# A change to a kernel

A Trainium2 kernel in raw Bass. Each change is traced through the code before it is run; then its result is given, and at the end why.

## The inputs

From the reference program:

~~~python
kernel_name = 'mk_xattn_ffn_d4_seqx_r8_10d64e'
~~~

The reference program's inputs, by name, type and shape:

~~~text
x: float32 [4, 256, 256]
ctx_1024: float32 [4, 256, 128]
fside_BxSx2_0: float32 [4, 256, 2]
L0_xattn_in_proj_w: float32 [256, 128]
L0_xattn_conv_w: float32 [256, 1, 4]
L0_xattn_conv_b: float32 [256]
L0_xattn_x_proj_w: float32 [40, 256]
L0_xattn_dt_proj_w: float32 [256, 8]
L0_xattn_dt_proj_b: float32 [256]
L0_xattn_A_log: float32 [256, 16]
L0_xattn_D: float32 [256]
L0_ffn_gate_w: float32 [8, 256]
L0_ffn_w1: float32 [8, 128, 256]
L0_ffn_w2: float32 [8, 256, 128]
L0_ffn_w3: float32 [8, 128, 256]
L0_ffn_sw1: float32 [128, 256]
L0_ffn_sw2: float32 [256, 128]
L0_ffn_sw3: float32 [128, 256]
L1_xattn_Wq: float32 [256, 256]
L1_xattn_Wkv: float32 [128, 512]
L1_xattn_Wout: float32 [256, 256]
L1_xattn_bout: float32 [256]
L1_ffn_w_fc: float32 [1024, 256]
L1_ffn_w_proj: float32 [256, 1024]
L2_xattn_Wq: float32 [128, 128]
L2_xattn_bq: float32 [128]
L2_xattn_Wk: float32 [128, 128]
L2_xattn_bk: float32 [128]
L2_ffn_norm1_w: float32 [256]
L2_ffn_norm2_w: float32 [256]
L2_ffn_wq: float32 [256, 2048]
L2_ffn_wk: float32 [256, 512]
L2_ffn_wv: float32 [256, 512]
L2_ffn_wo: float32 [2048, 256]
L2_ffn_gate_w: float32 [256, 8]
L2_ffn_w1: float32 [8, 256, 512]
L2_ffn_w3: float32 [8, 256, 512]
L2_ffn_w2: float32 [8, 512, 256]
L3_xattn_Wq: float32 [256, 2048]
L3_xattn_Wk: float32 [128, 2048]
L3_xattn_Wv: float32 [128, 2048]
L3_xattn_Wo: float32 [2048, 256]
L3_xattn_gq: float32 [128]
L3_xattn_gk: float32 [128]
L3_ffn_gate_w: float32 [64, 256]
L3_ffn_mask_up_w: float32 [8, 256, 8]
L3_ffn_gate_proj_w: float32 [8, 176, 256]
L3_ffn_up_proj_w: float32 [8, 176, 256]
L3_ffn_down_proj_w: float32 [8, 256, 176]
L3_ffn_inv_map: int32 [8, 8]
~~~

## The kernel

This version passes the check below. Parts that the changes do not touch are left out, as marked.

~~~python
from contextlib import ExitStack
import concourse.bass as bass
import numpy as np
from concourse import mybir
ALU = mybir.AluOpType
ACT = mybir.ActivationFunctionType
AX = mybir.AxisListType
F32 = mybir.dt.float32
BF16 = mybir.dt.bfloat16
I32 = mybir.dt.int32
U32 = mybir.dt.uint32
P = 128
B, S, D, C = 4, 256, 256, 128
TOK = B * S
NT = TOK // P
KD = D // P
HALF = 512
# ... lines 18 to 22 left out
        self.eng, self.sem, self.base, self.n = eng, sem, 0, 0
# ... lines 24 to 27 left out
    def enter(self, turn, per_turn):
        self.outer, self.per_turn = self.base + self.n, per_turn
        self.base, self.n = turn * per_turn + self.outer, 0
    def leave(self, turns):
        assert self.n == self.per_turn, (self.n, self.per_turn)
        self.base, self.n = self.outer + turns * self.per_turn, 0
# ... lines 34 to 37 left out
        numbers = [x.num for x in self.block]
        self.numbers = range(min(numbers), max(numbers) + 1)
# ... lines 40 to 54 left out
class Room:
    def __init__(self, tensor, size):
        self.tensor, self.size, self.at = tensor, size, 0
    def take(self, *shape, dt=F32, rows=P):
        n = int(np.prod(shape))
        words = n if dt in (F32, I32, U32) else (n + 1) // 2
        a = self.tensor[0:rows, self.at:self.at + words]
        self.at += words
        assert self.at <= self.size, (self.at, self.size)
        if dt != F32:
            a = a.bitcast(dt)
        names = " ".join(f"d{i}" for i in range(len(shape)))
        if len(shape) == 1:
            return a
        return a.rearrange(f"p ({names}) -> p {names}", **{f"d{i}": shape[i] for i in range(1, len(shape))})
def rsqrt_steps(dve, step, out, v, t1, t2, eps, src=None):
    step(dve.tensor_scalar(v, v if src is None else src, eps, None, ALU.add))
    step(dve.tensor_scalar(out.bitcast(I32), v.bitcast(I32), -0.5, float(0x5F3759DF), ALU.mult, ALU.add))
    for _ in range(3):
# ... lines 74 to 82 left out
    for _ in range(1):
# ... lines 84 to 102 left out
    def tensor(pe):
        pe.wait_ge(s["ident"], 3)
    def gpsimd(pool):
        pool.memset(g.ident, 0.0).then_inc(s["ident"], 1)
        pool.wait_ge(s["ident"], 1)
        pool.affine_select(out=g.ident, in_=g.ident, compare_op=ALU.not_equal, fill=1.0, base=0,
                           pattern=[[-1, P]], channel_multiplier=1).then_inc(s["ident"], 1)
        pool.wait_ge(s["ident"], 2)
        pool.tensor_copy(g.identb, g.ident).then_inc(s["ident"], 1)
        pool.memset(g.before, 0.0).then_inc(s["before"], 1)
        pool.wait_ge(s["before"], 1)
        for i in range(1, 8):
            pool.memset(g.before[:, i, 0:i], 1.0).then_inc(s["before"], 1)
    return dict(sync=sync, gpsimd=gpsimd, tensor=tensor)
# ... lines 117 to 120 left out
            eng.wait_ge(g.sem["layer_done"], count)
# ... lines 122 to 124 left out
    def gpsimd(pool):
        pool.sem_clear(s.numbers)
        pool.sem_inc(s["recycled"], 1)
# ... lines 128 to 134 left out
        step = g.dve_steps
# ... lines 136 to 155 left out
    def tensor(pe):
        for bank in range(4):
            kt, t0 = bank // 2, 4 * (bank % 2)
            pe.wait_ge(s["norm_ready"], NT * n + t0 + 4)
            for t in range(4):
                ins = pe.transpose(g.bank(bank)[:, t * P:(t + 1) * P], dst[:, t0 + t, kt * P:(kt + 1) * P], g.ident)
            ins.then_inc(s["xt_psum"], 1)
    def scalar(act):
        for bank in range(4):
# ... lines 165 to 175 left out
    g.xt_done = 4 * g.n_xt
    return [dict(vector=vector, tensor=tensor, scalar=scalar)]
def mamba(g):
# ... lines 179 to 181 left out
    ra.at = 0
    g.roomB.at = 0
# ... lines 184 to 191 left out
    zeros = rb.take(HALF, dt=BF16)
    xpad = ra.take(E2, B, S + TAPS - 1)
    u, dt, dtu, y = (ra.take(E2, TOK) for _ in range(4))
    e, th = ra.take(E2, TOK), ra.take(E2, TOK)
# ... lines 196 to 200 left out
    A = ra.take(E2 * NS)
# ... lines 202 to 292 left out
        act.activation(y_flat, x_flat, ACT.Tanh, scale=0.5).then_inc(s["m_thz"], 1)
# ... lines 294 to 298 left out
        act.activation(e, e, ACT.Exp, scale=-1.0).then_inc(s["m_e"], 1)
# ... lines 300 to 314 left out
        step = g.dve_steps
# ... lines 316 to 393 left out
            dve.tensor_tensor(xs, xs, g.bank(b), ALU.add).then_inc(s["layer_done"], 1)
    def gpsimd(pool):
        pool.memset(zeros, 0.0).then_inc(s["m_zeros"], 1)
        pool.wait_ge(s["m_zeros"], 1)
        for r in range(3):
            pool.tensor_copy(sel[32 * r:32 * r + 32], g.ident[32 * r:32 * r + 32, 32 * r:32 * r + 32]
                             .unsqueeze(2).to_broadcast([2 * NS, 2 * NS, P])).then_inc(s["m_sel"], 1)
            pool.wait_ge(s["m_sel"], r + 1)
        with pool.Fori(0, NS) as n:
            pool.wait_ge(s["m_scanned"], n * 2 + 4)
            pool.wait_ge(s["m_c_copied"], n + 1)
            pool.wait_ge(s["m_added1"], n + 1)
            pool.tensor_tensor(hC[:, 1, :], h[:, 1, :], c_all, ALU.mult).then_inc(s["m_hc1"], 1)
# ... lines 407 to 409 left out
        dict(tensor=tensor, scalar=scalar, vector=vector)]
def router(g, s, pre, w_gate, r, scores, early=lambda pe: None):
    E = 8
# ... lines 413 to 444 left out
        step = g.dve_steps
        logits = g.ps[:, 3 * HALF:3 * HALF + NT * E]
        t3 = lambda a: a.rearrange("p (t e) -> p t e", e=E)
        pair = [P, NT, E, E]
# ... lines 449 to 456 left out
        other, own = t3(r.sc).unsqueeze(2).to_broadcast(pair), t3(r.sc).unsqueeze(3).to_broadcast(pair)
# ... lines 458 to 475 left out
def router_room(g, room, n_cb):
    r = Bundle()
    r.sc, r.a, r.b, r.rank = (room.take(NT * 8) for _ in range(4))
    r.c = room.take(NT, 8)
    r.eq, r.gt = room.take(NT, 8, 8), room.take(NT, 8, 8)
    r.m = room.take(NT)
    r.cb = room.take(n_cb, TOK)
    return r
def ffn0(g):
    s, d = g.sem, g.d
    E, HID = 9, P
    room = g.roomA
    room.at = 0
    r = router_room(g, room, E)
    gc, uc, th, tt, hT = (room.take(2, HALF) for _ in range(5))
    wroom = g.roomB
    wroom.at = g.weights_at
    w_gate = wroom.take(KD, 8)
# ... lines 494 to 498 left out
        for kt in range(KD):
            sp.dma_start(w_up[:, kt], d["f0_up"][:, kt]).then_inc(s["f0_weights"], 16)
        sp.dma_start(w_down, d["f0_down"]).then_inc(s["f0_weights"], 16)
    def up(pe, half, e):
        q = (half * E + e) % 2
        pe.wait_ge(s["f0_read"], half * E + e + 1)
        for w in range(2):
            for kt in range(KD):
                ins = pe.matmul(g.bank(4 + 2 * q + w), w_up[:, kt, e, w * HID:(w + 1) * HID],
                                g.XT[:, kt, half * HALF:(half + 1) * HALF], start=(kt == 0), stop=(kt == KD - 1))
        ins.then_inc(s["f0_up_psum"], 1)
    def tensor(pe):
        def down(half, e):
            pe.wait_ge(s["f0_h"], half * E + e + 1)
            for t in range(4):
                ins = pe.matmul(g.bank(t, D), hT[:, (half * E + e) % 2, t * P:(t + 1) * P], w_down[:, e, :],
                                start=(e == 0), stop=(e == E - 1))
            ins.then_inc(s["f0_down"], 1)
        pe.wait_ge(s["f0_cb"], 16)
        for half in range(2):
            for e in range(E):
                if e + 1 < E:
                    up(pe, half, e + 1)
                elif half == 0:
                    up(pe, 1, 0)
                if e == 0:
                    pe.wait_ge(s["f0_sum_free"], half + 1)
                down(half, e)
    def scalar(act):
        for half in range(2):
# ... lines 529 to 533 left out
        step = g.dve_steps
# ... lines 535 to 538 left out
        for half in range(2):
# ... lines 540 to 554 left out
            dve.tensor_tensor(x4, x4, sums, ALU.add).then_inc(s["layer_done"], 1)
# ... lines 556 to 559 left out
    def credits(dve):
        dve.sem_inc(s["f0_read"], 2)
    base = g.done_count
    g.done_count += 2
    head = norm(g)
    r.xt_done = g.xt_done
    ranked = router(g, s, "f0_", w_gate, r, "sigmoid", early=lambda pe: up(pe, 0, 0))
    return [dict(sync=sync, vector=credits)] + head + [dict(tensor=weights_in)] + ranked + [
        dict(tensor=tensor, scalar=scalar, vector=vector)]
def attn1(g):
    s, d = g.sem, g.d
    H, HD, SLOT, PARTS, ROWS = 32, 8, 64, 6, 51
    HP = H // 2
    Q_SLOTS, K_SLOTS = (4, 2, 5), (5, 1, 4)
    room = g.roomA
    room.at = 0
# ... lines 576 to 584 left out
    w.at = g.weights_at
# ... lines 586 to 608 left out
    def tensor(pe):
# ... lines 610 to 631 left out
        def turn(t, D, A):
# ... lines 633 to 693 left out
            if D:
                pe.wait_ge(s["a1_ot"], t + 1)
                for qt in range(2):
                    for grp in range(H // 4):
                        at = 4 * HALF + (qt * (H // 4) + grp) * P
# ... lines 699 to 712 left out
        for bank in range(4):
# ... lines 714 to 724 left out
    def scalar(act):
# ... lines 726 to 728 left out
        for u in range(2 * NT + 1):
            if u < 2 * NT:
                i, which = u // 2, u % 2
                first = (Q_SLOTS, K_SLOTS)[which][0] * HD
# ... lines 733 to 737 left out
            if u:
# ... lines 739 to 743 left out
                first = (Q_SLOTS, K_SLOTS)[which][0] * HD
# ... lines 745 to 752 left out
        def turn(t, D, A):
# ... lines 754 to 763 left out
            for hp in range(HP):
# ... lines 765 to 767 left out
                if D:
                    act.wait_ge(s["a1_tsc"], t * HP + hp + 1)
                    act.wait_ge(s["a1_pv"], t * HP + hp + 1)
                    act.activation(PT[:, hp % 2].rearrange("p m k q -> p (m k q)"), g.ps[:, 2 * HALF:4 * HALF], ACT.Exp,
                                   scale=float(HD) ** -0.5).then_inc(s["a1_exp"], 1)
# ... lines 773 to 782 left out
        for bank in range(4):
            act.wait_ge(s["a1_at_psum"], bank + 1)
            act.copy(g.XT[:, bank // 2, (bank % 2) * HALF:(bank % 2 + 1) * HALF], g.bank(bank)).then_inc(s["a1_at"], 1)
    def gpsimd(pool):
        pool.memset(V[:, :, :, HD:], 1.0).then_inc(s["a1_ones"], 1)
        pool.memset(aug[0][:, :, :, PARTS * HD:], 0.0).then_inc(s["a1_ones"], 1)
        pool.memset(aug[1][:, :, :, PARTS * HD:], 1.0).then_inc(s["a1_ones"], 1)
        for u in range(2 * NT):
            a = aug[u % 2][:, u // 2]
            c = (Q_SLOTS, K_SLOTS)[u % 2][1] * HD
            pool.wait_ge(s["a1_aug"], u + 1)
            pool.tensor_copy(a[:, :, 3 * HD:4 * HD], a[:, :, c:c + HD]).then_inc(s["a1_dup2"], 1)
        pool.wait_ge(s["f1_wmax"], 1)
        pool.partition_all_reduce(f1.allmax[:, 1:3], f1.amax[:, 1:3], P, bass.bass_isa.ReduceOp.max).then_inc(s["f1_allmax"], 1)
    def vector(dve):
        step = g.dve_steps
# ... lines 799 to 809 left out
        flat = lambda a: a.rearrange("p i a b c -> p (i a b c)")
# ... lines 811 to 820 left out
        for u in range(2 * NT + 2):
# ... lines 822 to 830 left out
            if 1 <= u < 2 * NT + 1:
                v = u - 1
                i, which = v // 2, v % 2
                first = (Q_SLOTS, K_SLOTS)[which][0] * HD
# ... lines 835 to 853 left out
        def turn(t, D, A):
# ... lines 855 to 901 left out
        for k in range(4):
            xs = g.X[:, 2 * k:2 * k + 2, :]
            dve.wait_ge(s["a1_out"], k + 1)
            step(dve.tensor_tensor(xs, xs, g.bank(4 + k).rearrange("p (i d) -> p i d", d=D), ALU.add))
            dve.tensor_tensor(xs, xs, bias.unsqueeze(1).to_broadcast([P, 2, D]), ALU.add).then_inc(s["layer_done"], 1)
    head = norm(g)
    xt_done = g.xt_done
    g.done_count += 4
    return [dict(sync=sync, gpsimd=gpsimd)] + head + [dict(tensor=tensor, scalar=scalar, vector=vector)]
def ffn1(g):
    s = g.sem
    F = 4 * D // P
    f1 = g.f1
    amax, allmax, scale, inv = f1.amax, f1.allmax, f1.scale, f1.inv
    room = g.roomA
    room.at = 0
    hT = room.take(F, TOK)
# ... lines 919 to 924 left out
    hm, prod = room.take(1), room.take(2)
    flat = lambda a: a.rearrange("p a b -> p (a b)")
    def gpsimd(pool):
        pool.wait_ge(s["f1_amax"], 1)
        pool.partition_all_reduce(allmax[:, 0:1], amax[:, 0:1], P, bass.bass_isa.ReduceOp.max).then_inc(s["f1_allmax"], 1)
        pool.wait_ge(s["f1_hm"], 1)
        pool.partition_all_reduce(allmax[:, 3:4], hm, P, bass.bass_isa.ReduceOp.max).then_inc(s["f1_allmax"], 1)
        with pool.Fori(0, F // 4) as it:
            for q in range(4):
                pool.wait_ge(s["f1_magnitude"], it * 4 + q + 1)
                pool.tensor_tensor(tmp1[:, q], tmp1[:, q], tmp2[:, q], ALU.add).then_inc(s["f1_added"], 1)
    def tensor(pe):
        pe.wait_ge(s["f1_x8"], 1)
        for bank in range(2):
# ... lines 939 to 960 left out
    def scalar(act):
        for kt in range(KD):
# ... lines 963 to 966 left out
        with act.Fori(0, F // 2) as it:
            for q in range(2):
                f = it * 2 + q
                act.wait_ge(s["f1_h_psum"], f + 1)
                act.activation(hT[:, bass.ds(f, 1), :].rearrange("p f t -> p (f t)"),
                               g.ps[:, (4 + 2 * q) * HALF:(6 + 2 * q) * HALF], ACT.Relu, scale=prod[:, 0:1]).then_inc(s["f1_relu"], 1)
        act.wait_ge(s["f1_prod"], 2)
        with act.Fori(0, F // 4) as it:
            for q in range(4):
# ... lines 976 to 980 left out
                act.activation(tmp1[:, q], tmp1[:, q], ACT.Copy, scale=inv[:, 3:4]).then_inc(s["f1_scaled"], 1)
    def vector(dve):
        step = g.dve_steps
        dve.tensor_reduce(amax[:, 0:1], flat(g.XN), AX.X, ALU.max, apply_absolute_value=True).then_inc(s["f1_amax"], 1)
# ... lines 985 to 988 left out
        quantise(dve, step, flat(x8), flat(g.XN), inv[:, 0:1], t1, t2).then_inc(s["f1_x8"], 1)
        dve.wait_ge(s["f1_x8"], 1)
        dve.tensor_tensor(prod[:, 0:1], scale[:, 0:1], scale[:, 1:2], ALU.mult).then_inc(s["f1_prod"], 1)
# ... lines 992 to 995 left out
        dve.tensor_reduce(hm, hmax, AX.X, ALU.max).then_inc(s["f1_hm"], 1)
# ... lines 997 to 1025 left out
        dve.wait_ge(s["f1_h8"], F)
        dve.sem_inc(s["f1_sum"], 2)
        with dve.Fori(0, NT // 2) as it:
            for q in range(2):
# ... lines 1030 to 1032 left out
                dve.scalar_tensor_tensor(xi, g.bank(q, D), prod[:, 1:2], xi, ALU.mult, ALU.add).then_inc(s["f1_sum"], 1)
        dve.wait_ge(s["f1_sum"], NT + 2)
        dve.sem_inc(s["layer_done"], 1)
    g.done_count += 1
    return norm(g, transposed=False) + [
        dict(gpsimd=gpsimd, tensor=tensor, scalar=scalar, vector=vector)]
def attn2(g):
    s, d = g.sem, g.d
    room = g.roomA
    room.at = 0
# ... lines 1043 to 1047 left out
    w.at = g.weights_at
# ... lines 1049 to 1053 left out
    def tensor(pe):
        pe.wait_ge(s["a2_weights"], 32)
        for k in range(4):
            pe.matmul(g.bank(4 + k), w_qk[:, k // 2, :], g.CT[:, (k % 2) * HALF:(k % 2 + 1) * HALF],
                      start=True, stop=True).then_inc(s["a2_qk_psum"], 1)
    def tensor2(pe):
        pe.wait_ge(s["xt_ready"], xt_done)
# ... lines 1061 to 1069 left out
        for b in range(B):
# ... lines 1071 to 1080 left out
            for lt in range(2):
                i = 2 * b + lt
                bank = 4 + 2 * (b % 2) + lt
                if b >= 2:
                    pe.wait_ge(s["layer_done"], base + i - 3)
# ... lines 1086 to 1102 left out
    def vector(dve):
        step = g.dve_steps
# ... lines 1105 to 1109 left out
        def finish(b):
# ... lines 1111 to 1114 left out
            for lt in range(2):
                i = 2 * b + lt
                dve.wait_ge(s["a2_out"], i + 1)
                dve.tensor_tensor(g.X[:, i, :], g.X[:, i, :], g.bank(4 + 2 * (b % 2) + lt, S), ALU.add).then_inc(s["layer_done"], 1)
        for b in range(B):
            for t in range(2):
                i = 2 * b + t
                dve.wait_ge(s["a2_energy"], i + 1)
                dve.tensor_reduce(top[:, i:i + 1], g.bank(t, S), AX.X, ALU.max, negate=True).then_inc(s["a2_top"], 1)
# ... lines 1124 to 1126 left out
    base = g.done_count
    g.done_count += NT
    head = norm(g)
    xt_done = g.xt_done
    return [dict(sync=sync, tensor=tensor, scalar=scalar)] + head + [dict(tensor=tensor2, scalar=scalar2, vector=vector)]
ATTN3_WORDS = KD * 4 * P + 2 * KD * P + 4 * D
def attn3(g):
    s, d = g.sem, g.d
    KV, HQ, HD = 4, 4, P
    SCALE = float(HD) ** -0.5
    NU = HQ * B
    room = g.roomA
    room.at = 0
    g.XR = room.take(NT, D)
    qT, kT, V = room.take(HQ, TOK), room.take(TOK), room.take(NT, P)
    OT = room.take(HQ, TOK)
    Pn, PT = room.take(3, 3 * P), room.take(2, 3 * P)
    cos, sin = room.take(S), room.take(S)
    ra, rb = room.take(2, TOK), room.take(2, TOK)
    gain, mask = g.late.take(2), room.take(P, dt=BF16)
    top, total, inv = room.take(3, 2), room.take(3, 2), room.take(3, 2)
    slots = g.late.take(2, ATTN3_WORDS)
    def parts(q):
        w, at = slots[:, q], 0
        out = []
        for n, shape in ((KD * HQ * P, dict(k=KD)), (KD * P, dict(k=KD)), (KD * P, dict(k=KD)), (HQ * D, dict(k=HQ))):
            out.append(w[:, at:at + n].rearrange("p (k n) -> p k n", **shape))
            at += n
        return out
    def sync(sp):
        for a, name in ((gain, "a3_gain"), (cos, "a3_cos"), (sin, "a3_sin")):
            sp.dma_start(a, d[name]).then_inc(s["a3_small"], 16)
        with sp.Fori(0, KV // 2) as it:
            for q in range(2):
                sp.wait_ge(s["a3_turn"], it * 2 + q + 1)
                sp.dma_start(slots[:, q], d["a3_w"][bass.ds(it * 2 + q, 1), :, :].rearrange("a p n -> (a p) n"))\
                  .then_inc(s[f"a3_w{q}"], 16)
    def gpsimd(pool):
        pool.memset(mask, -1e30).then_inc(s["a3_mask"], 1)
        pool.wait_ge(s["a3_mask"], 1)
        pool.affine_select(out=mask, in_=mask, compare_op=ALU.is_gt, fill=0.0, base=0,
                           pattern=[[1, P]], channel_multiplier=-1).then_inc(s["a3_mask"], 1)
        with pool.Fori(0, KV) as kv:
            for r in range(5):
                dst = kT if r == 0 else qT[:, r - 1, :]
                pool.wait_ge(s["a3_turned"], kv * 5 + r + 1)
                pool.tensor_tensor(dst, ra[:, r % 2], rb[:, r % 2], ALU.add).then_inc(s["a3_rope"], 1)
    def tensor(pe):
        pe.wait_ge(s["a3_mask"], 2)
        pe.wait_ge(s["xt_ready"], xt_done)
        with pe.Fori(0, KV // 2) as it:
            for q in range(2):
# ... lines 1179 to 1201 left out
                def scores(u):
# ... lines 1203 to 1211 left out
                    pe.matmul(bank[:, 2 * P:3 * P], g.identb, mask, start=False, stop=True).then_inc(s["a3_scores"], 1)
                def turn(u):
                    pe.wait_ge(s["a3_prob"], kv * NU + u + 1)
                    if u:
                        pe.wait_ge(s["a3_pt"], kv * NU + u)
                    for k in range(3):
                        ins = pe.transpose(g.bank(3)[:, k * P:(k + 1) * P], Pn[:, u % 3, k * P:(k + 1) * P], g.ident)
                    ins.then_inc(s["a3_tr"], 1)
# ... lines 1220 to 1248 left out
    def scalar(act):
        with act.Fori(0, KV) as kv:
            for j, r in enumerate((0, 1, None, 2, 3, 4)):
# ... lines 1252 to 1260 left out
                act.copy(rb[64:P, r % 2], x[0:64]).then_inc(s["a3_swapped"], 1)
# ... lines 1262 to 1269 left out
            def copies(u):
# ... lines 1271 to 1273 left out
                act.copy(PT[:, u % 2, :], g.bank(3, 3 * P)).then_inc(s["a3_pt"], 1)
# ... lines 1275 to 1279 left out
    def vector(dve):
        step = g.dve_steps
# ... lines 1282 to 1284 left out
        with dve.Fori(0, KV) as kv:
# ... lines 1286 to 1324 left out
            for k in range(4):
                dve.wait_ge(s["a3_out"], kv * 4 + k + 1)
                xs = g.XN[:, 2 * k:2 * k + 2, :].rearrange("p i d -> p (i d)")
                ins = dve.tensor_tensor(xs, xs, g.bank(6 + k % 2), ALU.add)
                ins.then_inc(s["a3_added"], 1)
            dve.wait_ge(s["a3_added"], kv * 4 + 5)
            dve.sem_inc(s["a3_turn"], 1)
            step.leave(KV)
    def credits(dve):
        dve.sem_inc(s["a3_turn"], 2)
        dve.sem_inc(s["a3_added"], 1)
        dve.sem_inc(s["a3_rope"], 1)
    head = norm(g, transposed=False) + norm(g, src=g.XN, dst=g.XR, rms=True, gain=gain)
    xt_done = g.xt_done
    loads = dict(sync=sync, gpsimd=gpsimd, scalar=lambda act: act.wait_ge(s["a3_small"], 48),
# ... lines 1340 to 1443 stand in the diff
    H, HD = 16, P
    SCALE = float(HD) ** -0.5
    room = g.roomA
    room.at = 0
    norm_k, norm_q = room.take(2, NT, P), room.take(2, NT, P)
    kT, qT, V, OT = (room.take(2, TOK) for _ in range(4))
    sq = room.take(2, NT, P)
    Pn, PT = room.take(3, 2, S), room.take(2, 2, S)
    top, total, inv = room.take(3, 2), room.take(3, 2), room.take(3, 2)
# ... lines 1453 to 1485 left out
    def tensor(pe):
        pe.wait_ge(s["xt_ready"], xt_done)
# ... lines 1488 to 1531 left out
        def turn(t, units, jobs):
# ... lines 1533 to 1591 left out
    def scalar(act):
        act.wait_ge(s["a4_small"], 16)
        def job(t, slot, units):
# ... lines 1595 to 1606 left out
            elif what == "v":
                if units:
                    act.wait_ge(s["a4_pv"], t * 8 + 4 * q + 4)
                act.copy(V[:, q, :], src).then_inc(s["a4_v"], 1)
            else:
                if units:
                    act.wait_ge(s["a4_scores"], t * 8 + 4 * q + 4)
                dst, gain = (kT, 1) if what == "kt" else (qT, 0)
                act.activation(dst[:, q, :], src, ACT.Copy, scale=gains[:, gain:gain + 1]).then_inc(s[f"a4_{what}"], 1)
        def turn(t, units, jobs):
# ... lines 1617 to 1637 left out
    def gpsimd(pool):
        step = Steps(pool, s["a4_pool_steps"])
        def one(n, st):
            pool.wait_ge(s["a4_sq"], n * 4 + st + 1)
            pool.wait_ge(s["a4_rs_used"], n * 4 + st + 1)
            rsqrt_steps_pool(pool, step, rs[:, st % 2], ss[:, st % 2], ta, tb, consts)
            pool.sem_inc(s["a4_ss_read"], 1)
            pool.sem_inc(s["a4_rs"], 1)
        for k, value in enumerate((-0.5, 1.5, 1e-5)):
            step(pool.memset(consts[:, k], value))
        with pool.Fori(0, H // 2) as n:
            step.enter(n, 4 * RSQRT_STEPS_POOL)
            for st in range(4):
                one(n, st)
            step.leave(H // 2)
    def vector(dve):
        step = g.dve_steps
# ... lines 1655 to 1666 left out
        def turn(t, units, jobs):
# ... lines 1668 to 1691 left out
            if units:
                for k in range(4):
                    dve.wait_ge(s["a4_out"], t * 4 + k + 2)
                    xs = g.X[:, 2 * k:2 * k + 2, :].rearrange("p i d -> p (i d)")
# ... lines 1696 to 1703 left out
        dve.sem_inc(s["layer_done"], 1)
    def credits(dve):
        dve.sem_inc(s["a4_v_psum"], 2)
        dve.sem_inc(s["a4_ss_read"], 2)
        dve.sem_inc(s["a4_rs_used"], 2)
        dve.sem_inc(s["a4_out"], 1)
        dve.sem_inc(s["a4_added"], 3)
    g.done_count += 1
    head = norm(g)
    xt_done = g.xt_done
    return [dict(sync=sync, vector=credits)] + head + [dict(gpsimd=gpsimd, tensor=tensor, scalar=scalar, vector=vector)]
REST = 176 - P
UP_AT = 64
GU = 2 * P + UP_AT + REST
F5_WORDS = KD * GU + 2 * D + KD * P
def ffn5(g):
    s, d = g.sem, g.d
    G, GS, E = 8, 8, 64
    NU = 4
    ROWS = (REST, P)
    room = g.roomA
    room.at = 0
    sc, rep, we, flat_, soft, z = (room.take(NT, E) for _ in range(6))
# ... lines 1727 to 1731 left out
    cb = room.take(G, TOK)
    xg = room.take(2, KD, TOK)
    uc, th, tt, hT = (room.take(2, HALF) for _ in range(4))
    zeros = room.take(HALF, dt=BF16)
    pick, idx, wrap = room.take(E, rows=E), room.take(E, rows=E), room.take(E, rows=E)
    row = room.take(1, rows=E)
    w_gate = g.late2.take(KD, E)
    first_mu = g.late2.take(KD * P, rows=E)
    idx_i = g.late2.take(E, dt=I32, rows=E)
    slots = g.late2.take(2, F5_WORDS)
    def parts(q):
        w = slots[:, q]
        a, b = KD * GU, KD * GU + 2 * D
        return (w[:, 0:a].rearrange("p (k n) -> p k n", k=KD), w[:, a:b].rearrange("p (f n) -> p f n", f=2), w[0:E, b:])
# ... lines 1746 to 1754 left out
    def tensor(pe):
# ... lines 1756 to 1789 left out
        for kt in range(KD):
# ... lines 1791 to 1794 left out
        with pe.Fori(0, G // 2) as it:
            for q in range(2):
# ... lines 1797 to 1799 left out
                def up(u):
                    half, f = u // 2, u % 2
                    pe.wait_ge(s["f5_read"], n * 6 + (u if u < 2 else u + 2) + 1)
                    if u == 0:
                        pe.wait_ge(s["f5_xg"], n * 2 + 2)
                    for bank, at, m in ((4, 2 * P, UP_AT + REST),) if f == 0 else ((6, 0, P), (7, P, P)):
                        for kt in range(KD):
                            ins = pe.matmul(g.bank(bank, rows=m), gu[:, kt, at:at + m], xg[:, q, kt, half * HALF:(half + 1) * HALF],
                                            start=(kt == 0), stop=(kt == KD - 1))
                    ins.then_inc(s["f5_up_psum"], 1)
                def down(u):
                    half, f = u // 2, u % 2
                    pe.wait_ge(s["f5_h"], n * NU + u + 3)
                    for t in range(4):
                        i = 4 * half + t
                        ins = pe.matmul(g.ps[:, i * D:(i + 1) * D], hT[0:ROWS[f], f, t * P:(t + 1) * P], down_w[0:ROWS[f], 1 - f, :],
                                        start=False, stop=False, skip_group_check=True)
                    ins.then_inc(s["f5_down"], 1)
# ... lines 1818 to 1851 left out
    def gpsimd(pool):
        pool.iota(row.bitcast(I32), [[0, 1]], base=0, channel_multiplier=1).then_inc(s["f5_row"], 1)
    def vector(dve):
        step = g.dve_steps
# ... lines 1856 to 1867 left out
        dve.tensor_scalar(pick, idx, row, None, ALU.is_equal).then_inc(s["f5_pick"], 1)
# ... lines 1869 to 1871 left out
        dve.tensor_tensor(sc, logits, small[:, :, 0:1].to_broadcast([P, NT, E]), ALU.subtract).then_inc(s["f5_shifted"], 1)
# ... lines 1873 to 1882 left out
        dve.scalar_tensor_tensor(we, rep, 0.0, sc, ALU.is_lt, ALU.mult).then_inc(s["f5_we"], 1)
        dve.wait_ge(s["f5_flat_psum"], 1)
        step(dve.tensor_copy(flat_, g.bank(4).rearrange("p (t e) -> p t e", e=E)))
        dve.tensor_reduce(c, groups(flat_), AX.X, ALU.add).then_inc(s["f5_c"], 1)
# ... lines 1887 to 1894 left out
        dve.tensor_tensor(groups(soft), groups(soft), gm.unsqueeze(3).to_broadcast([P, NT, G, GS]), ALU.mult).then_inc(s["f5_soft"], 1)
# ... lines 1896 to 1901 left out
        for kt in range(KD):
            make_xg(0, kt, kt + 1)
        with dve.Fori(0, G // 2) as it:
            step.enter(it, 2 * 2 * NU)
            for q in range(2):
                n = it * 2 + q
                def unit(u):
                    b, half = u % 2, u // 2
                    m = ROWS[b]
                    up = g.bank(4)[UP_AT:UP_AT + REST] if b == 0 else g.bank(7)
# ... lines 1912 to 1918 left out
                    dve.tensor_tensor(hT[0:m, b], tt[0:m, b], uc[0:m, b], ALU.mult).then_inc(s["f5_h"], 1)
# ... lines 1920 to 1928 left out
        for k in range(4):
            xs = g.X[:, 2 * k:2 * k + 2, :].rearrange("p i d -> p (i d)")
            dve.tensor_tensor(xs, xs, g.bank(k), ALU.add).then_inc(s["layer_done"], 1)
    def credits(dve):
        dve.sem_inc(s["f5_down"], 2 * NU)
    g.done_count += 4
    head = norm(g)
    xt_done = g.xt_done
    return [dict(sync=sync, vector=credits)] + head + [dict(gpsimd=gpsimd, tensor=tensor, scalar=scalar, vector=vector)]
LAYERS = (mamba, ffn0, attn1, ffn1, attn2, recycle, attn3, moe3, attn4, ffn5,)
def program(nc, d, out, layers):
    with ExitStack() as ctx:
# ... lines 1941 to 1943 left out
        def sb(name, words):
            return Room(ctx.enter_context(nc.sbuf_tensor(name, [P, words], F32)), words)
        own = sb("own", 2 * NT * D + KD * TOK + TOK + P + P // 2 + 240)
        g.X = own.take(NT, D)
        g.XN = own.take(NT, D)
        g.XT = own.take(KD, TOK)
        g.CT = own.take(TOK)
        g.ident = own.take(P)
        g.identb = own.take(P, dt=BF16)
        g.stats = own.take(NT, 6)
        g.before = own.take(8, 8)
        g.mv = own.take(NT, 2)
        g.f1 = Bundle()
        g.f1.amax, g.f1.allmax, g.f1.scale, g.f1.inv, g.f1.inv_w = (own.take(4) for _ in range(5))
        g.var, g.rstd, g.t8a, g.t8b = (own.take(NT) for _ in range(4))
        g.roomA = sb("roomA", 25600)
# ... lines 1960 to 1962 left out
        g.late2.at = 11600
        psum = ctx.enter_context(nc.psum_tensor("psum", [P, 8 * HALF], F32))
        g.ps = psum
        g.bank = lambda b, n=HALF, rows=P: psum[0:rows, b * HALF:b * HALF + n]
        g.dve_steps = Steps(nc.vector, g.sem["dve_steps"])
        g.done_count = 0
        g.weights_at = 1200
        parts = [setup(g)]
        for make in layers:
            parts += [after_layer(g)] + make(g)
        def finish_sync(sp):
            sp.wait_ge(g.sem["layer_done"], g.done_count)
            sp.dma_start(out.rearrange("(i p) d -> p i d", p=P), g.X).then_inc(g.sem["out_stored"], 16)
            sp.wait_ge(g.sem["out_stored"], 16)
        parts.append(dict(sync=finish_sync))
        block = ctx.enter_context(nc.Block())
        @block.sync
        def _(sp):
# ... lines 1981 to 1984 left out
        def _(act):
# ... lines 1986 to 1989 left out
        def _(dve):
# ... lines 1991 to 1994 left out
        def _(pool):
# ... lines 1996 to 1999 left out
        def _(pe):
# ... lines 2001 to 2003 left out
def layout(i):
# ... lines 2005 to 2014 left out
    up = np.concatenate([np.concatenate([sw("w1"), sw("sw1")[None]]), np.concatenate([sw("w3"), sw("sw3")[None]])], axis=1)
# ... lines 2016 to 2026 left out
    d["a2_bias"] = np.stack([i["L2_xattn_bq"], i["L2_xattn_bk"]], axis=1)
    n = lambda k: i["L2_ffn_" + k]
    by_group = lambda w, m: tiles(w).reshape(P, KD, 4, m).transpose(2, 0, 1, 3).reshape(4, P, -1)
    d["a3_w"] = np.concatenate([by_group(n("wq"), 4 * P), by_group(n("wk"), P), by_group(n("wv"), P),
                                n("wo").reshape(4, 4, P, D).transpose(0, 2, 1, 3).reshape(4, P, -1)], axis=2)
    d["a3_gain"] = tiles(n("norm1_w"))
    inv_freq = (1.0 / np.float32(1e6) ** (np.arange(0, P, 2, dtype=np.float32) / P)).astype(np.float32)
    angle = inv_freq[:, None] * np.arange(S, dtype=np.float32)[None, :]
    d["a3_cos"] = np.concatenate([np.cos(angle), np.cos(angle)]).astype(np.float32)
    d["a3_sin"] = np.concatenate([-np.sin(angle), np.sin(angle)]).astype(np.float32)
# ... lines 2037 to 2042 stand in the diff
    by_head = lambda w: tiles(w).reshape(P, -1, 16, P).transpose(2, 0, 1, 3).reshape(16, P, -1)
    d["a4_qkv"] = np.concatenate([by_head(m("Wq")), by_head(m("Wk")), by_head(m("Wv"))], axis=2)
    d["a4_o"] = m("Wo").reshape(8, 2, P, D).transpose(0, 2, 1, 3).reshape(8, P, -1)
    d["a4_gains"] = np.stack([m("gq"), m("gk")], axis=1)
    o = lambda k: i["L3_ffn_" + k]
    d["f5_gate"] = tiles(o("gate_w").T)
    d["f5_inv"] = o("inv_map").reshape(64)
    gate, up = (o(k).transpose(0, 2, 1).reshape(8, KD, P, P + REST) for k in ("gate_proj_w", "up_proj_w"))
    gate_up = np.concatenate([gate[..., :P], up[..., :P], gate[..., P:], np.zeros((8, KD, P, UP_AT - REST), np.float32),
                              up[..., P:]], axis=3).transpose(0, 2, 1, 3).reshape(8, P, -1)
# ... lines 2053 to 2074 left out
~~~

## The check

Each version is built for the chip and then run in the instruction-level simulator with its race detector on. The run must end, and the outputs must be finite and agree with the reference within bounds. A version can fail by a data race, a semaphore race, a deadlock, NaN or inf, wrong values, a read of memory that it has not written, or a refusal by the build. The simulator fills memory that was never written with NaN and refuses most reads of bytes that still belong to an earlier tile.

## Change 1, to the kernel above

~~~diff
--- before.py
+++ after.py
@@ -1340,104 +1340,239 @@
                  vector=credits)
     return [loads] + head + [dict(tensor=tensor, scalar=scalar, vector=vector)]
 MOE3_WORDS = KD * 8 * P + 4 * D
+MOE3_BLOCKS = (2 * TOK + 8 * (P - 1)) // P
 def moe3(g):
     s, d = g.sem, g.d
-    E, F = 8, 4
-    NU = 2 * F
+    E, F, NB = 8, 4, MOE3_BLOCKS
+    WB = 3
     room = g.roomA
     room.at = NT * D
-    r = router_room(g, room, E)
-    uc, th, tt, hT = (room.take(2, HALF) for _ in range(4))
     gain, w_gate = g.late.take(2), g.late.take(KD, E)
-    zeros = room.take(HALF, dt=BF16)
     slots = g.late.take(2, MOE3_WORDS)
-    def parts(q):
-        w = slots[:, q]
+    slots = [slots[:, 0], slots[:, 1], room.take(MOE3_WORDS)]
+    sc, rank, b_, c = (room.take(NT, E) for _ in range(4))
+    eq, gt = room.take(NT, E, E), room.take(NT, E, E)
+    m = room.take(NT)
+    mask = room.take((NT + 1) * E, dt=BF16)
+    first, ones = room.take(P, dt=BF16), room.take(P, dt=BF16)
+    picked, prod = room.take(2, NT, E), room.take(2, NT, E)
+    weight, slot_f = room.take(2, NT), room.take(2, NT)
+    slot_i = room.take(2, NT, dt=U32)
+    place = room.take(NT, E)
+    over, blocks, base, ends = room.take(E, E), room.take(E), room.take(E), room.take(E)
+    table_f, table_e, table = room.take(NB, E), room.take(NB), room.take(NB, dt=U32)
+    steps_of = room.take(E + NB)
+    xg, xT = room.take(3, D), room.take(2, KD, P)
+    th, tt, hT = room.take(2, HALF), room.take(HALF), room.take(2, HALF)
+    yb = room.take(3, D)
+    got = room.take(2, NT, D)
+    none = room.take(D)
+    xs = g.nc.dram_tensor("m3_rows", [NB * P, D], F32).ap()
+    ys = g.nc.dram_tensor("m3_sums", [NB * P, D], F32).ap()
+    def parts(b):
+        w = slots[b % WB]
         return w[:, 0:KD * 8 * P].rearrange("p (k n) -> p k n", k=KD), w[:, KD * 8 * P:].rearrange("p (f n) -> p f n", f=F)
     def sync(sp):
         sp.dma_start(gain, d["m3_gain"]).then_inc(s["m3_small"], 16)
         sp.dma_start(w_gate, d["m3_gate"]).then_inc(s["m3_small"], 16)
-        with sp.Fori(0, E // 2) as it:
-            for q in range(2):
-                sp.wait_ge(s["m3_down"], (it * 2 + q + 1) * NU)
-                sp.dma_start(slots[:, q], d["m3_w"][bass.ds(it * 2 + q, 1), :, :].rearrange("a p n -> (a p) n"))\
-                  .then_inc(s[f"m3_w{q}"], 16)
-    def up(pe, it, n):
-        q, u = n // NU, n % NU
-        e, half, f = it * 2 + q, u // F, u % F
-        if u == 0:
-            pe.wait_ge(s[f"m3_w{q}"], it * 16 + 16)
-        pe.wait_ge(s["m3_read"], e * NU + u + 1)
-        for w in range(2):
+        sp.wait_ge(s["layer_done"], base_done)
+        sp.dma_start(steps_of, d["m3_steps"]).then_inc(s["m3_steps"], 16)
+        sp.wait_ge(s["m3_none"], 1)
+        sp.dma_start(xs.rearrange("(n p) d -> p n d", p=P), none.unsqueeze(1).to_broadcast([P, NB, D]))\
+          .then_inc(s["m3_cleared"], 16)
+        sp.wait_ge(s["m3_table"], 1)
+        def weights(b):
+            e = sp.value_load(table[0:1, b:b + 1], min_val=0, max_val=E - 1)
+            sp.dma_start(slots[b % WB], d["m3_w"][bass.ds(e, 1), :, :].rearrange("a p n -> (a p) n"))\
+              .then_inc(s[f"m3_w{b % WB}"], 16)
+        def rows(b):
+            sp.dma_start(xg[:, b % 3, :], xs[b * P:(b + 1) * P, :]).then_inc(s[f"m3_x{b % 3}"], 16)
+        def sums(b):
+            sp.wait_ge(s["m3_y"], b + 1)
+            sp.dma_start(ys[b * P:(b + 1) * P, :], yb[:, b % 3, :]).then_inc(s[f"m3_ys{b % 3}"], 16)
+        for b in range(WB):
+            weights(b)
+        sp.wait_ge(s["m3_scattered"], 2 * NT * 16)
+        for b in range(3):
+            rows(b)
+        for b in range(WB, NB):
+            sp.wait_ge(s["m3_down"], b - WB + 1)
+            weights(b)
+            rows(b)
+            sums(b - 3)
+        for b in range(NB - 3, NB):
+            sums(b)
+    def gpsimd(pool):
+        pool.wait_ge(s["layer_done"], base_done)
+        pool.memset(none, 0.0).then_inc(s["m3_none"], 1)
+        pool.memset(ones, 1.0).then_inc(s["m3_ones"], 1)
+        pool.memset(first, 1.0).then_inc(s["m3_first"], 1)
+        pool.wait_ge(s["m3_first"], 1)
+        pool.affine_select(out=first, in_=first, compare_op=ALU.is_gt, fill=0.0, base=0,
+                           pattern=[[1, P]], channel_multiplier=-1).then_inc(s["m3_first"], 1)
+        pool.wait_ge(s["m3_cleared"], 16)
+        pool.wait_ge(s["m3_slot"], 1)
+        for k in range(2):
+            for i in range(NT):
+                pool.indirect_dma_start(xs, bass.IndirectOffsetOnAxis(slot_i[:, k, i:i + 1], 0), g.XR[:, i, :], None,
+                                        bounds_check=NB * P - 1, oob_is_err=False).then_inc(s["m3_scattered"], 16)
+        for q in range(3):
+            pool.wait_ge(s[f"m3_ys{q}"], 16 * len(range(q, NB, 3)))
+        for i in range(NT):
+            for k in range(2):
+                pool.indirect_dma_start(got[:, k, i, :], None, ys, bass.IndirectOffsetOnAxis(slot_i[:, k, i:i + 1], 0),
+                                        bounds_check=NB * P - 1, oob_is_err=False).then_inc(s[f"m3_got{i % 4}"], 16)
+    def tensor(pe):
+        pe.wait_ge(s["m3_small"], 32)
+        pe.wait_ge(s["xt_ready"], xt_done)
+        for t in range(NT):
             for kt in range(KD):
-                c = (w * F + f) * P
-                ins = pe.matmul(g.bank(4 + 2 * (u % 2) + w), parts(q)[0][:, kt, c:c + P],
-                                g.XT[:, kt, half * HALF:(half + 1) * HALF], start=(kt == 0), stop=(kt == KD - 1))
-        ins.then_inc(s["m3_up_psum"], 1)
-    def tensor(pe):
-        pe.wait_ge(s["m3_cb"], 16)
-        pe.wait_ge(s["m3_zeros"], 1)
-        for b in range(4):
-            pe.matmul(g.bank(b), g.identb, zeros, start=True, stop=True)
-        def down(it, n):
-            q, u = n // NU, n % NU
-            half, f = u // F, u % F
-            pe.wait_ge(s["m3_h"], (it * 2 + q) * NU + u + 3)
-            for t in range(4):
-                i = 4 * half + t
-                ins = pe.matmul(g.ps[:, i * D:(i + 1) * D], hT[:, u % 2, t * P:(t + 1) * P], parts(q)[1][:, f, :],
-                                start=False, stop=False, skip_group_check=True)
+                ins = pe.matmul(g.ps[:, 3 * HALF + t * E:3 * HALF + (t + 1) * E], g.XT[:, kt, t * P:(t + 1) * P],
+                                w_gate[:, kt, :], start=(kt == 0), stop=(kt == KD - 1))
+        ins.then_inc(s["m3_logits"], 1)
+        pe.wait_ge(s["m3_first"], 2)
+        pe.wait_ge(s["m3_ones"], 1)
+        pe.wait_ge(s["m3_mask"], 2)
+        pe.matmul(g.bank(2, (NT + 1) * E), first, mask, start=True, stop=False)
+        for k in range(1, NT + 1):
+            ins = pe.matmul(g.ps[:, 2 * HALF + k * E:2 * HALF + (NT + 1) * E], ones, mask[:, 0:(NT + 1 - k) * E],
+                            start=False, stop=(k == NT))
+        ins.then_inc(s["m3_counts"], 1)
+        def turn(b):
+            pe.wait_ge(s[f"m3_x{b % 3}"], 16 * (b // 3) + 16)
+            if b >= 2:
+                pe.wait_ge(s["m3_xt"], 2 * b - 2)
+            for kt in range(KD):
+                ins = pe.transpose(g.bank(b % 2)[:, kt * P:(kt + 1) * P], xg[:, b % 3, kt * P:(kt + 1) * P], g.ident)
+            ins.then_inc(s["m3_turned"], 1)
+        def up(b):
+            pe.wait_ge(s[f"m3_w{b % WB}"], 16 * (b // WB) + 16)
+            pe.wait_ge(s["m3_xt"], 2 * b + 2)
+            if b >= 2:
+                pe.wait_ge(s["m3_h"], b - 1)
+            for w in range(2):
+                for f in range(F):
+                    for kt in range(KD):
+                        at = (w * F + f) * P
+                        ins = pe.matmul(g.bank(4 + 2 * (b % 2) + w)[:, f * P:(f + 1) * P], parts(b)[0][:, kt, at:at + P],
+                                        xT[:, b % 2, kt, :], start=(kt == 0), stop=(kt == KD - 1))
+                ins.then_inc(s["m3_gate" if w == 0 else "m3_up"], 1)
+        def down(b):
+            pe.wait_ge(s["m3_h"], b + 1)
+            if b >= 2:
+                pe.wait_ge(s["m3_y"], b - 1)
+            for f in range(F):
+                ins = pe.matmul(g.bank(2 + b % 2, D), hT[:, b % 2, f * P:(f + 1) * P], parts(b)[1][:, f, :],
+                                start=(f == 0), stop=(f == F - 1))
             ins.then_inc(s["m3_down"], 1)
-        def pair(it, last):
-            for n in range(2 * NU):
-                if n + 1 < 2 * NU:
-                    up(pe, it, n + 1)
-                elif not last:
-                    up(pe, it + 1, 0)
-                down(it, n)
-        with pe.Fori(0, E // 2 - 1) as it:
-            pair(it, False)
-        pair(E // 2 - 1, True)
+        pe.wait_ge(s["m3_slot"], 1)
+        turn(0)
+        turn(1)
+        up(0)
+        for b in range(NB):
+            if b + 2 < NB:
+                turn(b + 2)
+            if b + 1 < NB:
+                up(b + 1)
+            down(b)
     def scalar(act):
-        with act.Fori(0, E) as e:
-            for u in range(NU):
-                act.wait_ge(s["m3_up_psum"], e * NU + u + 1)
-                act.wait_ge(s["m3_h"], e * NU + u + 1)
-                act.activation(th[:, u % 2], g.bank(4 + 2 * (u % 2)), ACT.Tanh, scale=0.5).then_inc(s["m3_th"], 1)
+        act.wait_ge(s["m3_small"], 32)
+        act.wait_ge(s["m3_shift"], 1)
+        act.activation(b_, b_, ACT.Exp).then_inc(s["m3_exp"], 1)
+        def rows_in(b):
+            act.wait_ge(s["m3_turned"], b + 1)
+            if b >= 2:
+                act.wait_ge(s["m3_up"], b - 1)
+            for kt in range(KD):
+                act.activation(xT[:, b % 2, kt, :], g.bank(b % 2)[:, kt * P:(kt + 1) * P], ACT.Copy,
+                               scale=gain[:, kt:kt + 1]).then_inc(s["m3_xt"], 1)
+        rows_in(0)
+        rows_in(1)
+        for b in range(NB):
+            act.wait_ge(s["m3_gate"], b + 1)
+            if b >= 2:
+                act.wait_ge(s["m3_h"], b - 1)
+            act.activation(th[:, b % 2], g.bank(4 + 2 * (b % 2)), ACT.Tanh, scale=0.5).then_inc(s["m3_th"], 1)
+            if b + 2 < NB:
+                rows_in(b + 2)
+            act.wait_ge(s["m3_down"], b + 1)
+            if b >= 3:
+                act.wait_ge(s[f"m3_ys{b % 3}"], 16 * (b // 3))
+            act.copy(yb[:, b % 3, :], g.bank(2 + b % 2, D)).then_inc(s["m3_y"], 1)
     def vector(dve):
         step = g.dve_steps
-        dve.memset(zeros, 0.0).then_inc(s["m3_zeros"], 1)
-        dve.sem_inc(s["m3_h"], 2)
+        pair = [P, NT, E, E]
+        flat = lambda a: a.rearrange("p t e -> p (t e)")
+        dve.wait_ge(s["before"], 8)
+        dve.memset(mask[:, NT * E:], 0.0).then_inc(s["m3_mask"], 1)
+        dve.wait_ge(s["m3_logits"], 1)
+        step(dve.tensor_copy(flat(sc), g.ps[:, 3 * HALF:3 * HALF + NT * E]))
+        other, mine = sc.unsqueeze(2).to_broadcast(pair), sc.unsqueeze(3).to_broadcast(pair)
+        step(dve.tensor_tensor(eq, other, mine, ALU.is_equal))
+        step(dve.tensor_tensor(gt, other, mine, ALU.is_gt))
+        step(dve.tensor_tensor(eq, eq, g.before.unsqueeze(1).to_broadcast(pair), ALU.mult))
+        step(dve.tensor_tensor(gt, gt, eq, ALU.add))
+        step(dve.tensor_reduce(rank, gt, AX.X, ALU.add))
+        dve.tensor_scalar(mask[:, 0:NT * E], flat(rank), 1.5, None, ALU.is_lt).then_inc(s["m3_mask"], 1)
+        dve.tensor_scalar(flat(picked[:, 0]), flat(rank), 0.0, None, ALU.is_equal)
+        step(dve.tensor_scalar(flat(picked[:, 1]), flat(rank), 1.0, None, ALU.is_equal))
+        step(dve.tensor_reduce(m, sc, AX.X, ALU.max))
+        dve.tensor_tensor(b_, sc, m.unsqueeze(2).to_broadcast([P, NT, E]), ALU.subtract).then_inc(s["m3_shift"], 1)
+        dve.wait_ge(s["m3_steps"], 16)
+        dve.wait_ge(s["m3_counts"], 1)
+        counts = g.ps[:, 2 * HALF + NT * E:2 * HALF + (NT + 1) * E]
+        limits, numbers = steps_of[:, 0:E], steps_of[:, E:]
+        step(dve.tensor_tensor(over, counts.unsqueeze(2).to_broadcast([P, E, E]),
+                               limits.unsqueeze(1).to_broadcast([P, E, E]), ALU.is_gt))
+        step(dve.tensor_reduce(blocks, over, AX.X, ALU.add))
+        step(dve.tensor_tensor(over, g.before, blocks.unsqueeze(1).to_broadcast([P, E, E]), ALU.mult))
+        step(dve.tensor_reduce(base, over, AX.X, ALU.add))
+        before = g.ps[:, 2 * HALF:2 * HALF + NT * E].rearrange("p (t e) -> p t e", e=E)
+        step(dve.scalar_tensor_tensor(place, base.unsqueeze(1).to_broadcast([P, NT, E]), float(P), before,
+                                      ALU.mult, ALU.add))
+        for k in range(2):
+            ins = dve.tensor_tensor(prod[:, k], picked[:, k], place, ALU.mult)
+        step(ins)
+        step(dve.tensor_reduce(slot_f, prod, AX.X, ALU.add))
+        dve.tensor_copy(slot_i, slot_f).then_inc(s["m3_slot"], 1)
+        step(dve.tensor_tensor(ends, base, blocks, ALU.add))
+        step(dve.tensor_tensor(table_f, numbers.unsqueeze(2).to_broadcast([P, NB, E]),
+                               ends.unsqueeze(1).to_broadcast([P, NB, E]), ALU.is_ge))
+        step(dve.tensor_reduce(table_e, table_f, AX.X, ALU.add))
+        dve.tensor_scalar(table, table_e, float(E - 1), None, ALU.min).then_inc(s["m3_table"], 1)
+        dve.wait_ge(s["m3_exp"], 1)
+        step(dve.tensor_tensor(b_, b_, mask[:, 0:NT * E].rearrange("p (t e) -> p t e", e=E), ALU.mult))
+        step(dve.tensor_reduce(m, b_, AX.X, ALU.add))
+        step(dve.reciprocal(m, m))
+        step(dve.tensor_tensor(c, b_, m.unsqueeze(2).to_broadcast([P, NT, E]), ALU.mult))
+        for k in range(2):
+            ins = dve.tensor_tensor(prod[:, k], picked[:, k], c, ALU.mult)
+        step(ins)
+        step(dve.tensor_reduce(weight, prod, AX.X, ALU.add))
         step(dve.tensor_tensor(g.X, g.X, g.XN, ALU.add))
-        dve.wait_ge(s["m3_cb"], 16)
-        with dve.Fori(0, E) as e:
-            step.enter(e, 2 * NU)
-            for u in range(NU):
-                q, half = u % 2, u // F
-                c = r.cb[:, bass.ds(e, 1), half * HALF:(half + 1) * HALF].rearrange("p a t -> p (a t)")
-                dve.wait_ge(s["m3_up_psum"], e * NU + u + 1)
-                step(dve.scalar_tensor_tensor(uc[:, q], g.bank(5 + 2 * q), 0.5, c, ALU.mult, ALU.mult))
-                dve.wait_ge(s["m3_th"], e * NU + u + 1)
-                step(dve.scalar_tensor_tensor(tt[:, q], th[:, q], 1.0, g.bank(4 + 2 * q), ALU.add, ALU.mult))
-                dve.sem_inc(s["m3_read"], 1)
-                dve.wait_ge(s["m3_down"], e * NU + u + 2 * NU - 1)
-                dve.tensor_tensor(hT[:, q], tt[:, q], uc[:, q], ALU.mult).then_inc(s["m3_h"], 1)
-            step.leave(E)
-        for k in range(4):
-            xs = g.X[:, 2 * k:2 * k + 2, :].rearrange("p i d -> p (i d)")
-            if k == 0:
-                dve.wait_ge(s["m3_down"], E * NU + 2 * NU)
-            dve.tensor_tensor(xs, xs, g.bank(k), ALU.add).then_inc(s["layer_done"], 1)
+        for b in range(NB):
+            q = b % 2
+            dve.wait_ge(s["m3_th"], b + 1)
+            step(dve.scalar_tensor_tensor(tt, th[:, q], 1.0, g.bank(4 + 2 * q), ALU.add, ALU.mult))
+            dve.wait_ge(s["m3_up"], b + 1)
+            if b >= 2:
+                dve.wait_ge(s["m3_down"], b - 1)
+            dve.scalar_tensor_tensor(hT[:, q], tt, 0.5, g.bank(5 + 2 * q), ALU.mult, ALU.mult).then_inc(s["m3_h"], 1)
+            dve.wait_ge(s["m3_h"], b + 1)
+        for i in range(NT):
+            dve.wait_ge(s[f"m3_got{i % 4}"], 32 * (i // 4 + 1))
+            step(dve.scalar_tensor_tensor(g.X[:, i, :], got[:, 0, i, :], weight[:, 0, i:i + 1], g.X[:, i, :],
+                                          ALU.mult, ALU.add))
+            ins = dve.scalar_tensor_tensor(g.X[:, i, :], got[:, 1, i, :], weight[:, 1, i:i + 1], g.X[:, i, :],
+                                           ALU.mult, ALU.add)
+            if i % 2 == 1:
+                ins.then_inc(s["layer_done"], 1)
+    base_done = g.done_count
     g.done_count += 4
     head = norm(g, src=g.XN, dst=g.XR, rms=True, gain=gain)
-    r.xt_done = g.xt_done
-    def credits(dve):
-        dve.sem_inc(s["m3_down"], 2 * NU)
-        dve.sem_inc(s["m3_read"], 2)
-    wait = lambda eng: eng.wait_ge(s["m3_small"], 32)
-    return [dict(sync=sync, scalar=wait, tensor=wait, vector=credits)] + head + router(g, s, "m3_", w_gate, r, "softmax",
-                                                                          lambda pe: up(pe, 0, 0)) + [
-        dict(tensor=tensor, scalar=scalar, vector=vector)]
+    xt_done = g.xt_done
+    early = dict(sync=sync, gpsimd=gpsimd, scalar=lambda act: act.wait_ge(s["m3_small"], 32))
+    return [early] + head + [dict(tensor=tensor, scalar=scalar, vector=vector)]
 A4_QKV, A4_O = KD * P + 2 * P, D
 def attn4(g):
     s, d = g.sem, g.d
@@ -2037,6 +2172,7 @@
     up = tiles(np.concatenate([n("w1"), n("w3")], axis=2).transpose(1, 0, 2))
     down = n("w2").reshape(8, 4, P, D).transpose(0, 2, 1, 3)
     d["m3_w"] = np.concatenate([up.transpose(2, 0, 1, 3).reshape(8, P, -1), down.reshape(8, P, -1)], axis=2)
+    d["m3_steps"] = np.tile(np.concatenate([P * np.arange(8), np.arange(MOE3_BLOCKS)]).astype(np.float32), (P, 1))
     d["m3_gain"] = tiles(n("norm2_w"))
     d["m3_gate"] = tiles(n("gate_w"))
     m = lambda k: i["L3_xattn_" + k]
~~~

### Trace

1. Hunks in order.
 - `MOE3_BLOCKS` = (2048 + 1016)//128 = 23. The room layout is new: three weight slots (the third in roomA), and DRAM buffers `m3_rows` and `m3_sums`.
 - sync: clears `xs`, loads weights through `value_load`, moves rows and sums with per-slot semaphores.
 - gpsimd: builds `ones`, `first` and `none`, then issues 16 scatters on `m3_scattered` and 16 gathers on `m3_got0..3`.
 - tensor: logits in bank 3, counts in bank 2, transposes in banks 0/1, up in 4..7, down in 2/3.
 - scalar: exp, xT, tanh, yb. vector: ranks, slots, table, hT, combine.
 - `credits` and the `router` call are gone. `layout` gains `m3_steps`.

2. Space in roomA, in words. 2048 + 3072 = 5120. Routing arrays bring it to about 7289, xg and xT to 8569, th/tt/hT to 11129, yb to 11897, got to 15993, none to 16249. The limit is 25600. The takes from `g.late` keep their sizes and order.

3. Is the slot arithmetic right? `first[p,j]` is 1 for j > p, so `first` gives the earlier selected tokens in the tile. For k = 1, `ones` adds mask columns 0:64 to output columns 8:72. For k = 8 it adds 0:8 to 64:72. Columns 64:72 therefore hold the full counts on every partition. The limits 0, 128, ..., 896 give ceil(count/128), 8 at most. `g.before[:, i, 0:i]` makes `base` the sum of earlier experts' blocks. The table counts `ends` at or below n and is capped at 7. At most 23 blocks are needed. The numbers hold, and 0/1 masks are exact in bf16.

4. Are unused rows defined? `none` is set and `m3_none` waited for, the clear covers all 23 blocks, and the scatters wait for `m3_cleared` 16. `rows(0)` waits for `m3_scattered` = 256, the full total of 16 DMAs. Every row read has been written. Scatter destinations are distinct by construction.

5. PSUM. The logits follow `xt_ready`, so banks 0..3 have been evacuated. Counts in bank 2 are read by the `over` and `place` steps before `m3_slot`, which PE waits for ahead of `down(0)`. Logits in bank 3 were copied earlier still. `turn(2)` waits for `m3_xt` 2, when rows_in(0) has read bank 0. `up(2)` waits for `m3_h` 1, after tanh(0) and both DVE reads of banks 4/5. `down(2)` waits for `m3_y` 1. The groups in an up bank finish one after another, so each `start` clears only bits of finished columns, as the Trainium skill states for PSUM zero regions. Bank reuse is ordered.

6. SBUF rings.
 - b = 3: sync waits for `m3_down` 1, and then overwrites slot 0 and xg 0, both consumed by block 0.
 - b = 12: it waits for down 10, so block 9 is finished.
 - b = 22: down 20, block 19.
 - `yb` for b = 3 waits for `m3_ys0` 16. xT(2) waits for `m3_up` 1, th(2) for `m3_h` 1, hT(2) for `m3_down` 1.
 - `tt` is protected by DVE's wait on `m3_h` b+1.
 On `m3_w*`, `m3_x*` and `m3_ys*`, the next DMA of a slot is issued only after its predecessor was waited for through a consumer.

7. Could the loops stop? At b = 1 PE runs turn(3), up(2), down(1). turn(3) needs rows(3), issued after down(0), and xT(1). rows_in(3) on scalar needs `m3_up` 2, from up(1), already issued. sync reaches rows(4) after `sums(0)`, which needs y(0). y(0) needs down(0). The last trips, 21 and 22, skip turn, and trip 22 also skips up, consistently. The final `sums` cover 20..22. No cycle appears.

8. DVE chain. `picked[:,0]` has no increment, but a stepped instruction follows it on the same engine. `b_` is handed to scalar by `m3_shift` and returned by `m3_exp`. `mask` is completed ahead of later stepped work. In the combine, the first update of X[:, i] is stepped before the second reads it. `layer_done` rises on i = 1, 3, 5, 7, four times, matching `done_count += 4`.

9. Gathers. Pool issues, with no wait between them, i = 0..7 and k = 0, 1, each `.then_inc(s[f"m3_got{i % 4}"], 16)`. On `m3_got0` these are four DMAs: i = 0 (k 0, 1) and i = 4 (k 0, 1), 64 in total. DVE at i = 0 waits for 32 * (0 + 1) = 32, then reads `got[:, 0, 0]` and `got[:, 1, 0]`. At i = 4 it waits for 64.

10. Does anything keep the i = 4 increments behind the first wait? Just ahead of the loop Pool waits only for the `m3_ys*` totals; no line makes it wait for DVE's combine or for `m3_got0`. The issuing queue is one, but the Trainium skill says the sixteen SDMA engines finish independently, each posting its own +1, and that a shared semaphore lets a later DMA's early engine completions fill an earlier DMA's count. Fast engines may post for i = 4 while a slow one still owes i = 0, so 32 can be met by a mixture. The same holds for `m3_got1` (1, 5), `m3_got2` (2, 6) and `m3_got3` (3, 7). The wait for 64 at i = 4 is a full total and sound; the four waits for 32 are not.

11. Remaining places. `g.nc`, the creation of new semaphore names and the meaning of `after_layer` lie in left-out lines. The count group stops only on columns 64:72; whether that is accepted is left open here. The 23 `value_load` calls use registers whose supply is not shown. `table` is complete before `m3_table`.

12. Weighing: the arithmetic, rings and banks close. The concrete fault is the partial wait on `m3_got0..3`, where increments of DMAs in flight together can meet one wait. The stale read of `got` would be its consequence. The expected report is a semaphore race; the main doubt is whether the checker regards gathers on one queue as ordered.

Verdict before the run: it fails with a semaphore race (chance of passing: 39 in 100).

### Result

The version failed with a data race.

~~~text
RaceCondition: Single-core race (core 0)
WRITE(roomA) without proper synchronization with prior op WRITE(roomA) that updates twice_used_1 to 16, but this WRITE only waited on twice_used_1 >= 0 since its last clear or decrement (64 increments before that are not counted). The prior op is SDMA packets on HWDGE queue of SP (qSPDynamicHW) engines 0,1,2,3,4,5,6,7,8,9,10,11,12,13,14,15 (#29 on engine 0).
Prior Instruction I-119 :  SP DMACopy wait:S[layer_done]>=19 out=[dt.float32@roomA_set+7258:[[25600, 128], [1, 31]]] in=[dt.float32@m3_steps_dram_set:[[31, 128], [1, 31]]] queue=qSPDynamicHW mode=Copy oob_is_err=True cce_op=AluOpType.bypass single_packet=False ant_dge_precooked=True  update:S[twice_used_1]+=16
Current Instruction I-1507 : ACT TensorCopy wait:S[a3_proj]>=R[Activation_tmp_1504] out=[dt.float32@roomA_set+7168:[[25600, 128], [1, 512]]] in=[dt.float32@psum_set+2048:[[4096, 128], [1, 512]]] 
~~~

## Trying a fix

The prior op is SP's `m3_steps` load into `roomA` words 7258 to 7288. The current one is an ACT copy into words 7168 to 7679. After `g.XR`, `qT` and `kT`, `attn3` puts `V` at 7168, so that copy fills `V`. The load's wait, `layer_done` >= 19, is the change's `base_done`. `attn3` never raises `done_count`, so 19 holds before it runs. Pool has the same wait before its memsets: `ones` and `first` overlap `kT`, `none` overlaps `ra`. Both queues need an event after `attn3`'s last use. `xt_ready` at this layer's `xt_done` follows DVE's last `a3_added` wait and the new norm; PE already waits for it, and it needs no new semaphore. The patch also mends step 10's separate hazard: each wait on `m3_got0..3` becomes the full total, 64.

~~~diff
--- before.py
+++ after.py
@@ -1376,5 +1376,5 @@
         sp.dma_start(gain, d["m3_gain"]).then_inc(s["m3_small"], 16)
         sp.dma_start(w_gate, d["m3_gate"]).then_inc(s["m3_small"], 16)
-        sp.wait_ge(s["layer_done"], base_done)
+        sp.wait_ge(s["xt_ready"], xt_done)
         sp.dma_start(steps_of, d["m3_steps"]).then_inc(s["m3_steps"], 16)
         sp.wait_ge(s["m3_none"], 1)
@@ -1404,5 +1404,5 @@
             sums(b)
     def gpsimd(pool):
-        pool.wait_ge(s["layer_done"], base_done)
+        pool.wait_ge(s["xt_ready"], xt_done)
         pool.memset(none, 0.0).then_inc(s["m3_none"], 1)
         pool.memset(ones, 1.0).then_inc(s["m3_ones"], 1)
@@ -1561,5 +1561,5 @@
             dve.wait_ge(s["m3_h"], b + 1)
         for i in range(NT):
-            dve.wait_ge(s[f"m3_got{i % 4}"], 32 * (i // 4 + 1))
+            dve.wait_ge(s[f"m3_got{i % 4}"], 32 * (NT // 4))
             step(dve.scalar_tensor_tensor(g.X[:, i, :], got[:, 0, i, :], weight[:, 0, i:i + 1], g.X[:, i, :],
                                           ALU.mult, ALU.add))
~~~

SP and Pool now touch `roomA` only after the norm that follows `attn3`. Gain and gate loads stay ahead of the wait, and the norm needs neither `steps_of` nor Pool's constants, so no cycle appears. The gathers need no DVE progress, so waiting for 64 can be met. No space or semaphore is added. The doubt is a second fault hidden so far, in the count group, the indirect DMAs or left-out semaphore bookkeeping. Chance of passing: 73 in 100.

The patched version passed the check.

The pass confirms that, with both waits on `xt_ready`, the race is gone; no chip ran it. It cures the fault but over-orders: `a3_turn` at 6, two credits plus four turns, already marks the end of `attn3`, so the overlap with the new norm is lost. That `xt_ready` is raised only after the new norm rests on left-out lines of `norm`. The change to 64, never tested alone, makes the combine of tile i (0 to 3) wait for the gathers of tile i + 4 as well; the other later gathers may still run. The copy in the message does not fill all of `V`: its 512 words are half of the 1024. "The gathers need no DVE progress" is false: Pool waits for `m3_slot` and the `m3_ys` totals, which need DVE; they need none of the combine.

## Why change 1 failed

A wait orders only what the increments in its count prove; the code and the message both bear this out. Nor does SP's own order help: it leaves the `attn3` loads once `a3_turn` is 4, two credits plus turns 0 and 1, with two turns still to run. Before the change, the loads in `moe3`'s own `sync` went only to `g.late` (the body of `router` is mostly left out), and DVE's memset of `zeros` in roomA stood behind the norm in DVE's own order.

Pool reaches its memsets after its last `attn3` addition, and it is the last printed reader of `ra`, but no printed wait of Pool proves its last additions complete before the memset of `none`. For `first` and `ones`, which lie in `kT`, no printed wait kept them behind the end of `attn3`.

A chip would be harmed. A later `V` copy can overwrite the limits before DVE reads them, or the DMA can corrupt `V`, since the Trainium skill's architecture overview says that the engines synchronise only through semaphores.

The trace in hindsight. Step 2 added up roomA but compared it only with 25600, never with what `attn3` keeps in the same room after `room.at = 0`. No step visited `sp.wait_ge(s["layer_done"], base_done)`; it was silently taken to mean that the previous layer had ended. The printed `attn3` vector code ends in `dve.sem_inc(s["a3_turn"], 1)`, with no `layer_done`. Step 4 is right that the wait on `m3_none` orders the clear behind the memset, but it did not ask whose bytes `none` covers. Step 11 left `after_layer` open although `eng.wait_ge(g.sem["layer_done"], count)` is printed; it waits on that same semaphore.

Step 12 let the rings and banks close the matter and expected a semaphore race on `m3_got0..3`; the run reported a data race on roomA instead. Steps 9 and 10 describe a separate fault, and their argument holds: the i = 4 increments come neither after the wait for 32 nor after the i = 0 increments that it counts. No run shows it, because the first run stopped earlier and the patched version waits for the full 64 from the start.

To carry over. When a layer starts DMAs or memsets early in a reused room, compare the new word ranges with the buffers that earlier layers keep there, and check that a wait's count or an explicit drain puts each new write after the last use of those words.
